# A change to a kernel

A Trainium2 kernel in raw Bass. Each change is traced through the code before it is run; then its result is given, and at the end why.

## The inputs

From the reference program:

~~~python
kernel_name = 'mk_gnn_preln_d2_gnn_r8_231b46'
~~~

The reference program's inputs, by name, type and shape:

~~~text
x: float32 [12500, 128]
src: int32 [412500]
dst: int32 [412500]
edge_attr_16: float32 [412500, 16]
edge_weight: float32 [412500]
L0_gnn_eW1: float32 [272, 128]
L0_gnn_eb1: float32 [128]
L0_gnn_eW2: float32 [128, 128]
L0_gnn_eb2: float32 [128]
L0_gnn_nW1: float32 [256, 128]
L0_gnn_nb1: float32 [128]
L0_gnn_nW2: float32 [128, 128]
L0_gnn_nb2: float32 [128]
L1_gnn_W0: float32 [128, 64]
L1_gnn_b0: float32 [64]
L1_gnn_W1: float32 [128, 64]
L1_gnn_b1: float32 [64]
L1_gnn_fc0: float32 [64, 1]
L1_gnn_bf0: float32 [1]
L1_gnn_fc1: float32 [64, 1]
L1_gnn_bf1: float32 [1]
~~~

## The kernel

This version passes the check below. Parts that the changes do not touch are left out, as marked.

~~~python
from contextlib import ExitStack
import concourse.bass as bass
from concourse import mybir
P = 128
D = 128
DE = 16
FO = 64
IN_WORDS = 20
W_IN, DST_IN = 16, 17
WORDS = 32
PART_WORDS = 3 * DE // 2
W_AT, LO_AT, DST_AT = 24, 25, 26
STACK = 8 * DE
CH = 4
RING = 4
COLS = 16
EPS = 1e-5
def up(a, b):
    return (a + b - 1) // b * b
def wait(eng, s, value):
    if not isinstance(value, int) or value > 0:
        eng.wait_ge(s, value)
def looped(eng, steps, body):
    body(0)
    with eng.Fori(1, steps) as i:
        body(i)
def looped_to_last(eng, steps, body):
    body(0)
    with eng.Fori(1, steps - 1) as i:
# ... lines 30 to 43 stand in the diff
    STEPS = C // COLS
    HW = NB // 4 * COLS
    assert HW <= 512 and NB % 8 == 0 and C % (2 * COLS) == 0 and CHUNKS % RING == 0 and NB < STEPS
    recs = nc.dram_tensor("recs", [SLOTS, WORDS], f32).ap()
    dst_tab = nc.dram_tensor("dst_tab", [NB * P, 3 * D], bf16).ap()
    node_dr = nc.dram_tensor("node_dr", [NB * P, 2 * D], f32).ap()
    blk_dr = nc.dram_tensor("blk_dr", [GC * P], i32).ap()
    hop_tab = nc.dram_tensor("hop_tab", [NB * P, 2 * FO], f32).ap()
    x1_dr = nc.dram_tensor("x1_dr", [NB * P, D], f32).ap()
    hop2_tab = nc.dram_tensor("hop2_tab", [NB * P, FO + 1], f32).ap()
    ctx = ExitStack()
    with ctx:
        def sb(name, shape, dt=f32, stack=ctx):
            return stack.enter_context(nc.sbuf_tensor(name, shape, dt))
        def sem(name):
            return ctx.enter_context(nc.semaphore(name))
        big_a = sb("big_a", [P, NB, 3 * D // 2])
        big_b = sb("big_b", [P, NB, D])
        src_tab = big_a[:, :, :].bitcast(bf16).rearrange("p b (s f) -> p b s f", s=3)
        ident = sb("ident", [P, P])
        iota_n = sb("iota_n", [P, P])
        eps = sb("eps", [P, 1])
        blk_row = sb("blk_row", [1, GC * P], i32)
        def tile_blocks(eng, first, n):
            _, blocks = nc.values_load_multi_w_load_instructions(
                blk_row[0:1, bass.ds(first, n)], engines=[eng.engine], min_val=0, max_val=NB - 1,
                skip_runtime_bounds_check_because="the table was clamped to the blocks' numbers")
            return list(blocks)
        with ExitStack() as st:
            spare = big_b[:, :, :].rearrange("p b f -> p (b f)")
            at = [0]
            def from_spare(words):
                at[0] += words
                assert at[0] <= NB * D
                return spare[:, at[0] - words:at[0]]
            src_i = from_spare(C).bitcast(i32)
            lo = from_spare(C)
            cmp = from_spare(GC * NB).rearrange("p (c b) -> p c b", b=NB)
            base = from_spare(NB * COLS).rearrange("p (b c) -> p b c", c=COLS)
            hi = sb("hi", [P, C], bf16, stack=st)
            iota_b = sb("iota_b", [P, NB, COLS], bf16, stack=st)
# ... lines 85 to 88 left out
            hot = sb("hot", [P, 2, NB, COLS], bf16, stack=st)
            prod = sb("prod", [P, NB, COLS], stack=st)
# ... lines 91 to 109 left out
            stats = sb("stats", [P, 2, 6], stack=st)
            mv = sb("mv", [P, 2, 2], stack=st)
            sd = sb("sd", [P, 2], stack=st)
            rstd = sb("rstd", [P, 2], stack=st)
            nmr = sb("nmr", [P, 2], stack=st)
            ps = st.enter_context(nc.psum_tensor("ps1", [P, 8, 512], f32))
# ... lines 116 to 124 left out
            s_st, s_mv, s_sd, s_rs, s_nm = sem("n_stats"), sem("n_mean_var"), sem("n_std"), sem("n_rstd"), sem("n_shift")
# ... lines 126 to 145 left out
            def _(sp):
                sp.dma_start(src_i, src).then_inc(s_src, 16)
                sp.dma_start(wn[:, :], w_node).then_inc(s_w, 16)
                sp.dma_start(bn[:, :], b_node.partition_broadcast(P)).then_inc(s_w, 16)
# ... lines 150 to 153 left out
                def load(i):
                    for u in range(2):
                        wait(sp, s_built, (i * 2 + u - 1) * 4)
                        sp.dma_start(edge[:, u, :, :], e_v[:, bass.ds((i * 2 + u) * COLS, COLS), :]).then_inc(s_edge[u], 16)
# ... lines 158 to 193 left out
            def _(v):
# ... lines 195 to 208 left out
                def one_hot(n, u):
                    return v.tensor_tensor(hot[:, u, :, :], hi[:, bass.ds(n * COLS, COLS)].unsqueeze(1).to_broadcast([P, NB, COLS]),
                                           iota_b[:, :, :], ALU.is_equal)
# ... lines 212 to 235 left out
                def rank(i):
                    for u in range(2):
# ... lines 238 to 251 left out
                        v.tensor_copy(rec[:, u, :, LO_AT:LO_AT + 1], lo[:, bass.ds(n * COLS, COLS)].unsqueeze(2)).then_inc(s_built, 1)
                        v.wait_ge(s_rank, n + 1)
                        v.tensor_tensor(prod[:, :, :].rearrange("p (g b) c -> p g (b c)", g=4), hot[:, u, :, :].rearrange("p (g b) c -> p g (b c)", g=4),
                                        ps[:, 0:4, 0:HW], ALU.mult).then_inc(s_prod, 1)
                        v.wait_ge(s_prod, n + 1)
                        v.tensor_reduce(pos_f[:, u, :], prod[:, :, :].rearrange("p b c -> p c b"), AX.X, ALU.add).then_inc(s_red, 1)
                        v.wait_ge(s_red, n + 1)
                        v.tensor_copy(pos[:, u, :], pos_f[:, u, :]).then_inc(s_pos, 1)
                def node(i):
                    v.wait_ge(s_x, i * 16 + 16)
                    for t in range(2):
                        v.bn_stats(stats[:, t, :], xn[:, t, :]).then_inc(s_st, 1)
                    v.wait_ge(s_st, i * 2 + 2)
                    v.sem_inc(s_turn_v, 1)
                    for t in range(2):
                        v.bn_aggr(mv[:, t, :], stats[:, t, :]).then_inc(s_mv, 1)
                    v.wait_ge(s_sd, i + 1)
                    v.reciprocal(rstd[:, :], sd[:, :]).then_inc(s_rs, 1)
                    v.wait_ge(s_rs, i + 1)
                    v.scalar_tensor_tensor(out=nmr[:, :], in0=mv[:, :, 0], scalar=-1.0, in1=rstd[:, :],
                                           op0=ALU.mult, op1=ALU.mult).then_inc(s_nm, 1)
                    wait(v, s_nst, i * 32)
                    v.wait_ge(s_h, i * 2 + 2)
                    v.tensor_tensor(node_st[:, :, 1, :], xn[:, :, :], h[:, :, :], ALU.add).then_inc(s_ev, 1)
                    v.wait_ge(s_mm, i + 1)
                    v.tensor_tensor(tmp[:, :, :, :].rearrange("p t s f -> p t (s f)"), ps[:, 5:7, 0:2 * D],
                                    bn[:, 0:2 * D].unsqueeze(1).to_broadcast([P, 2, 2 * D]), ALU.add).then_inc(s_ev, 1)
                    v.tensor_tensor(node_st[:, :, 0, :], ps[:, 5:7, 2 * D:3 * D],
                                    bn[:, 2 * D:3 * D].unsqueeze(1).to_broadcast([P, 2, D]), ALU.add).then_inc(s_ev, 1)
# ... lines 281 to 291 left out
            def _(act):
                act.wait_ge(s_eps, 1)
                def node(i):
                    wait(act, s_ev, i * 3)
                    act.dma_start(xn[:, :, :], x_v[:, bass.ds(i * 2, 2), :]).then_inc(s_x, 16)
                    act.wait_ge(s_mv, i * 2 + 2)
                    act.activation(sd[:, :], mv[:, :, 1], ACT.Sqrt, bias=eps[:, :]).then_inc(s_sd, 1)
                    act.wait_ge(s_nm, i + 1)
                    for t in range(2):
                        act.activation(h[:, t, :], xn[:, t, :], ACT.Relu, bias=nmr[:, t:t + 1], scale=rstd[:, t:t + 1]).then_inc(s_h, 1)
                    act.wait_ge(s_tp, i + 1)
                    act.activation(hT[:, :, :].rearrange("p a b -> p (a b)"), ps[:, 4, 0:2 * P], ACT.Copy).then_inc(s_hT, 1)
                    act.wait_ge(s_nsp, i * 10 + 10)
                    act.sem_inc(s_turn_a, 1)
                    act.wait_ge(s_ev, i * 3 + 3)
                    act.dma_start(tab_v[:, bass.ds(i * 2, 2), :], dst_st[:, :, :, :].rearrange("p t s f -> p t (s f)")).then_inc(s_nst, 16)
                    act.dma_start(nod_v[:, bass.ds(i * 2, 2), :], node_st[:, :, :, :].rearrange("p t s f -> p t (s f)")).then_inc(s_nst, 16)
# ... lines 309 to 311 left out
            def _(pe):
                pe.wait_ge(s_c, 6)
                pe.wait_ge(s_id, 1)
                def quarter(u, g):
                    return hot[:, u, g * NB // 4:(g + 1) * NB // 4, :].rearrange("p b c -> p (b c)")
                for g in range(4):
                    last = pe.matmul(ps[:, g, 0:HW], ones[:, :], zero[:, :], start=True, stop=False, skip_group_check=True)
                last.then_inc(s_used, 2)
                with pe.Fori(0, STEPS // 2) as i:
                    for u in range(2):
                        pe.wait_ge(s_hot, i * 2 + u + 1)
                        for g in range(4):
                            last = pe.matmul(ps[:, g, 0:HW], ones[:, :], quarter(u, g), start=False, stop=False, skip_group_check=True)
                        last.then_inc(s_used, 1)
                pe.wait_ge(s_base, 1)
                for g in range(4):
                    pe.matmul(ps[:, g, 0:HW], ident[:, :], base[:, g * NB // 4:(g + 1) * NB // 4, :].rearrange("p b c -> p (b c)"),
                              start=True, stop=False, skip_group_check=True)
                pe.wait_ge(s_w, 32)
                def rank(i):
                    for u in range(2):
                        n = i * 2 + u
                        pe.wait_ge(s_hot2, n + 1)
                        wait(pe, s_prod, n)
                        for g in range(4):
                            pe.matmul(ps[:, g, 0:HW], rest[:, :], quarter(1 - u, g), start=False, stop=False, skip_group_check=True)
                            last = pe.matmul(ps[:, g, 0:HW], below[:, :], quarter(u, g), start=False, stop=False, skip_group_check=True)
                        last.then_inc(s_rank, 1)
                def node(i):
                    pe.wait_ge(s_h, i * 2 + 2)
                    for t in range(2):
                        last = pe.transpose(ps[:, 4, t * P:(t + 1) * P], h[:, t, :], ident[:, :])
                    last.then_inc(s_tp, 1)
                    pe.wait_ge(s_hT, i + 1)
                    wait(pe, s_ev, i * 3)
                    for t in range(2):
                        last = pe.matmul(ps[:, 5 + t, 0:3 * D], hT[:, t, :], wn[:, :], start=True, stop=True)
                    last.then_inc(s_mm, 1)
                with_nodes(pe, rank, node)
        with ExitStack() as st:
            w_f = sb("w_f", [P, 2, D], stack=st)
            w_part = sb("w_part", [P, 3, 2, D], bf16, stack=st)
            we = sb("we", [P, D], bf16, stack=st)
            w2 = sb("w2", [P, D], stack=st)
            b2 = sb("b2", [P, CH, D], bf16, stack=st)
            ones = sb("ones_l0", [P, P], bf16, stack=st)
            ident_b = sb("ident_b", [P, P], bf16, stack=st)
            rec = sb("rec_l0", [P, RING, CH, WORDS], stack=st)
            gat = sb("gat_l0", [P, RING, CH, 3, D], bf16, stack=st)
            dup = sb("dup", [P, 2, CH, STACK], bf16, stack=st)
            hot = sb("hot_l0", [P, RING, CH, P], stack=st)
            hot_b = sb("hot_b", [P, 2, CH, P], bf16, stack=st)
            hotT = sb("hotT", [P, 2, CH * P], bf16, stack=st)
            featT = sb("featT", [STACK, 2, CH * P], bf16, stack=st)
            hid = sb("hid", [P, 2, CH * P], stack=st)
            msg = sb("msg", [P, 2, CH * D], stack=st)
            ps = st.enter_context(nc.psum_tensor("ps2", [P, 8, 512], f32))
            hotT_ps = [ps[:, c, 0:256].bitcast(bf16) for c in range(2)]
            featT_ps = [ps[:, 7, 256 * c:256 * c + 256].bitcast(bf16) for c in range(2)]
            PRE1, PRE2, SUMS = 2, 3, 4
            s_w, s_zero, s_wp = sem("e_weights"), sem("e_zeroed"), sem("e_weight_parts")
            s_rec = [sem(f"e_rec{r}") for r in range(RING)]
            s_gat = [sem(f"e_gathered{r}") for r in range(RING)]
            s_hot, s_tp, s_cp, s_z = sem("e_hot"), sem("e_transposed"), sem("e_copied"), sem("e_pre1")
            s_hid, s_mp, s_m, s_ag, s_add = sem("e_hid"), sem("e_pre2"), sem("e_msg"), sem("e_tile_sums"), sem("e_added")
            s_turn, s_load_turn = sem("e_turn"), sem("e_load_turn")
            rec_v = recs.rearrange("(k t p) w -> k p t w", t=CH, p=P)
            ZEROED = 4 + 6 + 1
            HOTS = 5
            block = st.enter_context(nc.Block())
            @block.sync
            def _(sp):
                sp.dma_start(w_f[:, 0, :], w_edge).then_inc(s_w, 16)
                sp.dma_start(w_f[:, 1, :], e_b2.partition_broadcast(P)).then_inc(s_w, 16)
                sp.dma_start(w2[:, :], e_w2).then_inc(s_w, 16)
                def load(i, r):
                    k = i * RING + r
                    wait(sp, s_tp, k - RING + 1)
                    sp.sem_inc(s_load_turn, 1)
                    wait(sp, s_gat[r], i * (16 * CH))
                    sp.dma_start(rec[:, r, :, :], rec_v[bass.ds(k, 1), :, :, :].rearrange("k p t w -> (k p) t w")).then_inc(s_rec[r], 16)
                looped(sp, CHUNKS // RING, lambda i: [load(i, r) for r in range(RING)])
            @block.gpsimd
            def _(pool):
                def gather(i, r):
                    k = i * RING + r
                    pool.wait_ge(s_rec[r], i * 16 + 16)
                    pool.sem_inc(s_turn, 1)
                    if not isinstance(i, int) or i > 0:
                        pool.wait_ge(s_z, k - RING + 1)
                        pool.sem_inc(s_turn, 1)
                    for t in range(CH):
                        pool.indirect_dma_start(gat[:, r, t, :, :].rearrange("p s f -> p (s f)"), None, dst_tab,
                                                bass.IndirectOffsetOnAxis(ap=rec[:, r, t, DST_AT:DST_AT + 1].bitcast(i32), axis=0)).then_inc(s_gat[r], 16)
                looped(pool, CHUNKS // RING, lambda i: [gather(i, r) for r in range(RING)])
            @block.vector
            def _(v):
# ... lines 409 to 412 left out
                begun(v.memset(dup[:, :, :, :], 0.0))
                begun(v.memset(b2[:, :, :], 0.0))
                begun(v.memset(ones[:, :], 1.0))
                begun(v.tensor_copy(ident_b[:, :], ident[:, :]))
                v.wait_ge(s_zero, 4)
                def one_hot(k, i, r):
                    v.wait_ge(s_rec[r], i * 16 + 16)
                    wait(v, s_ag, k - RING + 1)
                    v.tensor_tensor(hot[:, r, :, :], rec[:, r, :, LO_AT:LO_AT + 1].to_broadcast([P, CH, P]),
                                    iota_n[:, :].unsqueeze(1).to_broadcast([P, CH, P]), ALU.is_equal).then_inc(s_hot, 1)
                    wait(v, s_tp, k - 1)
                    parts = rec[:, r, :, 0:PART_WORDS].bitcast(bf16)
                    for at, n in ((0, 3), (4, 2), (6, 1)):
                        v.tensor_copy(dup[:, r % 2, :, at * DE:(at + n) * DE], parts[:, :, 0:n * DE]).then_inc(s_hot, 1)
                    v.wait_ge(s_hot, k * HOTS + 1)
                    v.tensor_copy(hot_b[:, r % 2, :, :], hot[:, r, :, :]).then_inc(s_hot, 1)
                def add(k, r, blocks):
                    v.wait_ge(s_ag, k + 1)
                    for t in range(CH):
                        into = big_b[:, bass.ds(blocks[t], 1), :].rearrange("p a f -> p (a f)")
                        wait(v, s_add, k * CH + t)
                        v.tensor_tensor(into, into, ps[:, SUMS + r % 2, t * D:(t + 1) * D], ALU.add).then_inc(s_add, 1)
                def chunk(i):
                    first, last = isinstance(i, int) and i == 0, isinstance(i, int) and i > 0
                    skip = CH if first else 0
# ... lines 438 to 445 stand in the diff
                v.wait_ge(s_w, 48)
                for s in range(3):
                    v.tensor_copy(w_part[:, s, :, :], w_f[:, :, :]).then_inc(s_wp, 1)
                    v.wait_ge(s_wp, 2 * s + 1)
                    v.tensor_tensor(w_f[:, :, :], w_f[:, :, :], w_part[:, s, :, :], ALU.subtract).then_inc(s_wp, 1)
                    v.wait_ge(s_wp, 2 * s + 2)
                for s, (a, b) in enumerate(((0, 64), (64, 96), (96, 128))):
                    begun(v.tensor_copy(we[a:b, :], w_part[a:b, s, 0, :]))
# ... lines 454 to 459 stand in the diff
            def _(act):
                def copies(k, r):
                    act.wait_ge(s_tp, k + 1)
                    act.activation(hotT[:, r % 2, :], hotT_ps[r % 2], ACT.Copy).then_inc(s_cp, 1)
                    act.activation(featT[:, r % 2, :], featT_ps[r % 2], ACT.Copy).then_inc(s_cp, 1)
                def silu_msg(k, r):
                    act.wait_ge(s_mp, k + 1)
                    wait(act, s_ag, k - 1)
                    act.activation(msg[:, r % 2, :], ps[:, PRE2, :], ACT.Silu).then_inc(s_m, 1)
                def silu_hid(k, r):
# ... lines 470 to 482 stand in the diff
                pe.wait_ge(s_w, 48)
                pe.wait_ge(s_zero, ZEROED)
                def transposes(k, r):
                    pe.wait_ge(s_hot, k * HOTS + HOTS)
                    for t in range(CH):
                        pe.transpose(hotT_ps[r % 2][:, t * P:(t + 1) * P], hot_b[:, r % 2, t, :], ident_b[:, :])
                    for t in range(CH):
                        last = pe.transpose(featT_ps[r % 2][:, t * P:(t + 1) * P], dup[:, r % 2, t, :], ident_b[:, :])
                    last.then_inc(s_tp, 1)
# ... lines 492 to 504 stand in the diff
                def pre2(k, r):
                    pe.wait_ge(s_hid, k + 1)
                    pe.matmul(ps[:, PRE2, :], ones[:, :], b2[:, :, :].rearrange("p t f -> p (t f)"), start=True, stop=False, skip_group_check=True)
                    for t in range(CH):
                        last = pe.matmul(ps[:, PRE2, t * D:(t + 1) * D], hid[:, r % 2, t * P:(t + 1) * P], w2[:, :], start=False, stop=True,
                                         skip_group_check=True)
                    last.then_inc(s_mp, 1)
                def sums(k, r):
                    pe.wait_ge(s_m, k + 1)
                    wait(pe, s_add, (k - 1) * CH)
                    for t in range(CH):
                        last = pe.matmul(ps[:, SUMS + r % 2, t * D:(t + 1) * D], hot[:, r, t, :], msg[:, r % 2, t * D:(t + 1) * D],
# ... lines 517 to 553 stand in the diff
            s_pe, s_t, s_u1, s_u2 = sem("u_products"), sem("u_copied"), sem("u_part"), sem("u_silu")
            s_x1, s_st, s_mv, s_rs, s_nm, s_h2, s_hop = (sem("u_x1"), sem("u_stats"), sem("u_mean_var"), sem("u_rstd"),
                                                         sem("u_shift"), sem("u_h2"), sem("u_hop"))
            s_turn2, s_sd2, s_turn_v2 = sem('u_turn'), sem('u_std'), sem('u_turn_v')
            s_xa = sem("u_x1_part")
            s_out = [sem("u_stored0"), sem("u_stored1")]
            nod_v = node_dr.rearrange("(b p) f -> p b f", p=P)
            x1_v = x1_dr.rearrange("(b p) f -> p b f", p=P)
# ... lines 562 to 564 left out
            def _(sp):
                sp.dma_start(wu[:, :], w_update).then_inc(s_w, 16)
                sp.dma_start(bu[:, :], n_b2.partition_broadcast(P)).then_inc(s_w, 16)
                def quads(i):
                    for u in range(2):
                        wait(sp, s_x1, (i * 2 + u) - 1)
                        sp.dma_start(nd[:, u, :, :], nod_v[:, bass.ds(i * 8 + 4 * u, 4), :]).then_inc(s_nd[u], 16)
                looped(sp, NQ // 2, quads)
            @block.gpsimd
            def _(pool):
                def quads(i):
                    for u in range(2):
                        n = i * 2 + u
                        pool.wait_ge(s_x1, n + 1)
                        pool.sem_inc(s_turn2, 1)
                        pool.dma_start(x1_v[:, bass.ds(i * 8 + 4 * u, 4), :], x1[:, u, :, :]).then_inc(s_out[u], 16)
                        pool.wait_ge(s_hop, n + 1)
                        pool.sem_inc(s_turn2, 1)
                        pool.dma_start(hop_v[:, bass.ds(i * 8 + 4 * u, 4), :], hop[:, u, :, :]).then_inc(s_out[u], 16)
# ... lines 584 to 667 stand in the diff
                rec = sb(name + "_rec", [P, RING, CH, WORDS], stack=st)
                gat = sb(name + "_gat", [P, RING, CH, 2 * FO + 4], stack=st)
                hot = sb(name + "_hot", [P, RING, CH, P], stack=st)
                ps = st.enter_context(nc.psum_tensor(name + "_ps", [P, 8, 512], f32))
                s_rec = [sem(f"{name}_recs{r}") for r in range(RING)]
                s_gat = [sem(f"{name}_gathered{r}") for r in range(RING)]
                s_hot, s_ag, s_add, s_zero, s_turn = (sem(name + "_hots"), sem(name + "_group_sums"), sem(name + "_added"),
                                                      sem(name + "_zeroed"), sem(name + "_turn"))
                s_load_turn = sem(name + "_load_turn")
                rec_v = recs.rearrange("(k t p) w -> k p t w", t=CH, p=P)
                def bank(r, t):
                    return ps[:, 2 * r + t // 2, t % 2 * 256:t % 2 * 256 + cols]
                block = st.enter_context(nc.Block())
                @block.sync
                def _(sp):
                    def load(i, r):
                        k = i * RING + r
                        wait(sp, s_hot, (k - RING + 1) * CH)
                        sp.sem_inc(s_load_turn, 1)
                        wait(sp, s_gat[r], i * (16 * CH))
                        sp.dma_start(rec[:, r, :, :], rec_v[bass.ds(k, 1), :, :, :].rearrange("k p t w -> (k p) t w")).then_inc(s_rec[r], 16)
                    looped(sp, CHUNKS // RING, lambda i: [load(i, r) for r in range(RING)])
                @block.gpsimd
                def _(pool):
                    if ones_at is not None:
                        pool.memset(gat[:, :, :, ones_at:ones_at + 1], 1.0).then_inc(s_zero, 1)
                    def gather(i, r):
                        k = i * RING + r
                        pool.wait_ge(s_rec[r], i * 16 + 16)
                        pool.sem_inc(s_turn, 1)
                        if not isinstance(i, int) or i > 0:
                            pool.wait_ge(s_ag, k - RING + 1)
                            pool.sem_inc(s_turn, 1)
                        for t in range(CH):
                            pool.indirect_dma_start(gat[:, r, t, 0:width], None, table,
                                                    bass.IndirectOffsetOnAxis(ap=rec[:, r, t, DST_AT:DST_AT + 1].bitcast(i32), axis=0)).then_inc(s_gat[r], 16)
                    looped(pool, CHUNKS // RING, lambda i: [gather(i, r) for r in range(RING)])
                @block.vector
                def _(v):
                    v.memset(into_tile, 0.0).then_inc(s_zero, 1)
                    v.wait_ge(s_zero, 2 if ones_at is not None else 1)
                    def one_hot(k, i, r):
                        v.wait_ge(s_rec[r], i * 16 + 16)
                        wait(v, s_ag, k - RING + 1)
                        for t in range(CH):
                            v.tensor_scalar(hot[:, r, t, :], iota_n[:, :], rec[:, r, t, LO_AT:LO_AT + 1], rec[:, r, t, W_AT:W_AT + 1],
                                            ALU.is_equal, ALU.mult).then_inc(s_hot, 1)
                    def add(k, r, blocks):
                        v.wait_ge(s_ag, k + 1)
                        for t in range(CH):
                            into = into_tile[:, bass.ds(blocks[t], 1), :].rearrange("p a f -> p (a f)")
                            wait(v, s_add, k * CH + t)
                            v.tensor_tensor(into, into, bank(r, t), ALU.add).then_inc(s_add, 1)
                    def chunk(i):
# ... lines 722 to 732 left out
                def _(pe):
                    pe.wait_ge(s_zero, 2 if ones_at is not None else 1)
                    def sums(i, r):
                        k = i * RING + r
                        pe.wait_ge(s_hot, k * CH + CH)
                        pe.wait_ge(s_gat[r], i * (16 * CH) + 16 * CH)
                        wait(pe, s_add, (k - RING + 1) * CH)
                        for t in range(CH):
                            last = pe.matmul(bank(r, t), hot[:, r, t, :], gat[:, r, t, 0:cols], start=True, stop=True)
                        last.then_inc(s_ag, 1)
# ... lines 743 to 754 left out
        with ExitStack() as st:
# ... lines 756 to 767 left out
            s_w, s_x, s_g, s_gs, s_out = sem("o_weights"), sem("o_x1"), sem("o_gate"), sem("o_sigmoid"), sem("o_stored")
# ... lines 769 to 774 left out
            def _(sp):
                sp.dma_start(bh[:, :, :].rearrange("p a b -> p (a b)"), b_hop.partition_broadcast(P)).then_inc(s_w, 16)
                sp.dma_start(fcs[:, :, :].rearrange("p a b -> p (a b)"), fc.partition_broadcast(P)).then_inc(s_w, 16)
                sp.dma_start(bfs[:, :], bf.partition_broadcast(P)).then_inc(s_w, 16)
                def tiles(i):
                    wait(sp, s_res, i * 2)
                    sp.dma_start(xr[:, :, :], x1_v[:, bass.ds(i * BL, BL), :]).then_inc(s_x, 16)
                    sp.wait_ge(s_res, i * 2 + 2)
                    sp.dma_start(out_v[:, bass.ds(i * BL, BL), :], res[:, :, :]).then_inc(s_out, 16)
                looped(sp, NT, tiles)
                sp.wait_ge(s_out, NT * 16)
            @block.vector
            def _(v):
                v.wait_ge(s_w, 48)
                def tiles(i):
                    v.wait_ge(s_x, i * 16 + 16)
                    for hop in range(2):
# ... lines 792 to 808 left out
                        v.tensor_reduce(gate[:, :], z[:, :, :], AX.X, ALU.add).then_inc(s_g, 1)
                        v.wait_ge(s_gs, n + 1)
                        link(v.scalar_tensor_tensor(out=z[:, :, :], in0=y[:, :, :], scalar=0.0, in1=gate[:, :].unsqueeze(2).to_broadcast([P, BL, FO]),
                                                    op0=ALU.min, op1=ALU.mult))
                        v.scalar_tensor_tensor(out=z[:, :, :], in0=y[:, :, :], scalar=0.0, in1=z[:, :, :],
                                               op0=ALU.max, op1=ALU.add).then_inc(s_rows, 1)
                        v.wait_ge(s_rows, n + 1)
                        if hop == 0:
                            wait(v, s_out, i * 16)
                        v.tensor_tensor(res[:, :, hop * FO:(hop + 1) * FO], z[:, :, :], xr[:, :, hop * FO:(hop + 1) * FO],
                                        ALU.add).then_inc(s_res, 1)
                looped(v, NT, tiles)
            @block.scalar
            def _(act):
                act.wait_ge(s_w, 48)
                def tiles(i):
                    for hop in range(2):
                        act.wait_ge(s_g, i * 2 + hop + 1)
                        act.activation(gate[:, :], gate[:, :], ACT.Sigmoid, bias=bfs[:, hop:hop + 1]).then_inc(s_gs, 1)
                looped(act, NT, tiles)
def kernel(x, src, dst, edge_attr_16, edge_weight, L0_gnn_eW1, L0_gnn_eb1, L0_gnn_eW2, L0_gnn_eb2, L0_gnn_nW1,
# ... lines 830 to 835 left out
    x, src, dst, attr, weight = map(np.asarray, (x, src, dst, edge_attr_16, edge_weight))
    eW1, nW1 = np.asarray(L0_gnn_eW1), np.asarray(L0_gnn_nW1)
    n, e = x.shape[0], src.shape[0]
# ... lines 839 to 842 left out
    src_pad[:e] = src
    edges = np.zeros((P * cols, IN_WORDS), np.float32)
    edges[:e, :DE] = attr
    edges[:e, W_IN] = weight
    edges.view(np.int32)[:e, DST_IN] = dst
    row = lambda *parts: np.concatenate([np.asarray(p).reshape(-1) for p in parts])
    ins = {
        "x": x_pad, "src": src_pad.reshape(P, cols), "edges": edges,
        "w_node": np.concatenate([eW1[:D], eW1[D:2 * D], nW1[:D]], axis=1),
        "b_node": row(L0_gnn_eb1, np.zeros(D, np.float32), L0_gnn_nb1),
        "w_edge": np.tile(eW1[2 * D:], (P // DE, 1)), "e_w2": np.asarray(L0_gnn_eW2),
        "e_b2": row(L0_gnn_eb2),
        "w_update": np.concatenate([nW1[D:], np.asarray(L0_gnn_nW2), np.asarray(L1_gnn_W0), np.asarray(L1_gnn_W1)], axis=1),
        "n_b2": row(L0_gnn_nb2), "b_hop": row(L1_gnn_b0, L1_gnn_b1), "fc": row(L1_gnn_fc0, L1_gnn_fc1),
        "bf": row(L1_gnn_bf0, L1_gnn_bf1),
    }
    ins = {k: np.ascontiguousarray(v) for k, v in ins.items()}
# ... lines 860 to 865 stand in the diff
~~~

## The check

Each version is built for the chip and then run in the instruction-level simulator with its race detector on. The run must end, and the outputs must be finite and agree with the reference within bounds. A version can fail by a data race, a semaphore race, a deadlock, NaN or inf, wrong values, a read of memory that it has not written, or a refusal by the build. The simulator fills memory that was never written with NaN and refuses most reads of bytes that still belong to an earlier tile.

## Change 1, to the kernel above

~~~diff
--- before.py
+++ after.py
@@ -30,14 +30,14 @@
         body(i)
     body(steps - 1)
 def sizes(n_nodes, n_edges):
-    return up(n_nodes + 1, 8 * P) // P, up(up(n_edges, P) // P, 2 * COLS)
-def gnn(nc, x, src, edges, w_node, b_node, w_edge, e_w2, e_b2, w_update, n_b2, b_hop, fc, bf, out):
+    return up(n_nodes + P, 8 * P) // P, up(up(n_edges, P) // P, 2 * COLS)
+def gnn(nc, n_nodes, n_edges, x, src, edges, w_node, b_node, w_edge, e_w2, e_b2, w_update, n_b2, b_hop, fc, bf, out):
     f32, bf16, i32 = mybir.dt.float32, mybir.dt.bfloat16, mybir.dt.int32
     ALU, ACT, AX = mybir.AluOpType, mybir.ActivationFunctionType, mybir.AxisListType
     NB = x.shape[0] // P
     C = src.shape[1]
-    SLOTS = up(P * C + NB * (P - 1), RING * CH * P)
-    TILES = SLOTS // P
+    TILES = up((n_edges + up(n_nodes, P) // P * (P - 1)) // P, RING * CH)
+    SLOTS = TILES * P + up(P * C - n_edges, RING * CH * P)
     GC = up(TILES, P) // P
     CHUNKS = TILES // CH
     NQ = NB // 4
@@ -438,8 +438,8 @@
                     blocks = [None] * skip + tile_blocks(v, i * (RING * CH) - CH + skip, RING * CH - skip)
                     for r in range(RING):
                         k = i * RING + r
-                        if not (last and r == RING - 1):
-                            one_hot(k + 1, i + (r + 1) // RING, (r + 1) % RING)
+                        if not (last and r >= RING - 2):
+                            one_hot(k + 2, i + (r + 2) // RING, (r + 2) % RING)
                         if not (first and r == 0):
                             add(k - 1, (r - 1) % RING, blocks[r * CH:(r + 1) * CH])
                 one_hot(0, 0, 0)
@@ -454,6 +454,7 @@
                     begun(v.tensor_copy(b2[32 * s:32 * s + 1, :, :], w_part[32 * s:32 * s + 1, s, 1:2, :].to_broadcast([1, CH, D])))
                 begun(v.memset(big_b[:, :, :], 0.0))
                 v.wait_ge(s_zero, ZEROED)
+                one_hot(1, 0, 1)
                 looped_to_last(v, CHUNKS // RING, chunk)
                 add(CHUNKS - 1, RING - 1, tile_blocks(v, (CHUNKS - 1) * CH, CH))
             @block.scalar
@@ -470,13 +471,16 @@
                     act.wait_ge(s_z, k + 1)
                     act.activation(hid[:, r % 2, :], ps[:, PRE1, :], ACT.Silu).then_inc(s_hid, 1)
                 def chunk(i):
+                    last = isinstance(i, int) and i > 0
                     for r in range(RING):
                         k = i * RING + r
-                        copies(k, r)
+                        if not (last and r == RING - 1):
+                            copies(k + 1, (r + 1) % RING)
                         if not (isinstance(k, int) and k == 0):
                             silu_msg(k - 1, (r - 1) % RING)
                         silu_hid(k, r)
-                looped(act, CHUNKS // RING, chunk)
+                copies(0, 0)
+                looped_to_last(act, CHUNKS // RING, chunk)
                 silu_msg(CHUNKS - 1, RING - 1)
             @block.tensor
             def _(pe):
@@ -492,13 +496,11 @@
                 def pre1(k, i, r, blocks):
                     pe.wait_ge(s_cp, k * 2 + 2)
                     pe.matmul(ps[:, PRE1, :], we[:, :], featT[:, r % 2, :], start=True, stop=False, skip_group_check=True)
+                    pe.wait_ge(s_gat[r], i * (16 * CH) + 16 * CH)
                     for t in range(CH):
                         for s in range(3):
                             pe.matmul(ps[:, PRE1, t * P:(t + 1) * P], src_tab[:, bass.ds(blocks[t], 1), s, :].rearrange("p a f -> p (a f)"),
                                       hotT[:, r % 2, t * P:(t + 1) * P], start=False, stop=False, skip_group_check=True)
-                    pe.wait_ge(s_gat[r], i * (16 * CH) + 16 * CH)
-                    for t in range(CH):
-                        for s in range(3):
                             last = pe.matmul(ps[:, PRE1, t * P:(t + 1) * P], gat[:, r, t, s, :], ident_b[:, :],
                                              start=False, stop=(s == 2), skip_group_check=True)
                     last.then_inc(s_z, 1)
@@ -517,37 +519,40 @@
                                          start=True, stop=True)
                     last.then_inc(s_ag, 1)
                 def chunk(i):
+                    last = isinstance(i, int) and i > 0
                     blocks = tile_blocks(pe, i * (RING * CH), RING * CH)
                     for r in range(RING):
                         k = i * RING + r
                         first = isinstance(k, int) and k == 0
-                        transposes(k, r)
+                        if not (last and r == RING - 1):
+                            transposes(k + 1, (r + 1) % RING)
                         if not first:
                             pre2(k - 1, (r - 1) % RING)
                         pre1(k, i, r, blocks[r * CH:(r + 1) * CH])
                         if not first:
                             sums(k - 1, (r - 1) % RING)
-                looped(pe, CHUNKS // RING, chunk)
+                transposes(0, 0)
+                looped_to_last(pe, CHUNKS // RING, chunk)
                 pre2(CHUNKS - 1, RING - 1)
                 sums(CHUNKS - 1, RING - 1)
         with ExitStack() as st:
             wu = sb("wu", [P, 3 * D], stack=st)
             bu = sb("bu", [P, D], stack=st)
             nd = sb("nd", [P, 2, 4, 2 * D], stack=st)
-            sums0 = sb("sums0", [P, 4, D], stack=st)
-            t1 = sb("t1", [P, 4, P], stack=st)
-            u1 = sb("u1", [P, 4, D], stack=st)
-            u2 = sb("u2", [P, 4, D], stack=st)
-            t2 = sb("t2", [P, 4, P], stack=st)
+            sums0 = sb("sums0", [P, 2, 4, D], stack=st)
+            t1 = sb("t1", [P, 2, 4, P], stack=st)
+            u1 = sb("u1", [P, 2, 4, D], stack=st)
+            u2 = sb("u2", [P, 2, 4, D], stack=st)
+            t2 = sb("t2", [P, 2, 4, P], stack=st)
             x1 = sb("x1", [P, 2, 4, D], stack=st)
-            h2 = sb("h2", [P, 4, D], stack=st)
-            t3 = sb("t3", [P, 4, P], stack=st)
+            h2 = sb("h2", [P, 2, 4, D], stack=st)
+            t3 = sb("t3", [P, 2, 4, P], stack=st)
             hop = sb("hop", [P, 2, 4, D], stack=st)
-            stats = sb("stats2", [P, 4, 6], stack=st)
-            mv = sb("mv2", [P, 4, 2], stack=st)
-            sd = sb("sd2", [P, 4], stack=st)
-            rstd = sb("rstd2", [P, 4], stack=st)
-            nmr = sb("nmr2", [P, 4], stack=st)
+            stats = sb("stats2", [P, 2, 4, 6], stack=st)
+            mv = sb("mv2", [P, 2, 4, 2], stack=st)
+            sd = sb("sd2", [P, 2, 4], stack=st)
+            rstd = sb("rstd2", [P, 2, 4], stack=st)
+            nmr = sb("nmr2", [P, 2, 4], stack=st)
             ps = st.enter_context(nc.psum_tensor("ps3", [P, 8, 512], f32))
             s_w = sem("u_weights")
             s_nd = [sem("u_nodes0"), sem("u_nodes1")]
@@ -584,84 +589,105 @@
                 looped(pool, NQ // 2, quads)
                 for u in range(2):
                     pool.wait_ge(s_out[u], NQ // 2 * 32)
+            def after(i, steps, step, u):
+                return i * (2 * steps) + (2 * step + u + 1)
+            def bank(u, b):
+                return ps[:, 4 * u + b, :].rearrange("p (t f) -> p t f", t=4)
             @block.vector
             def _(v):
                 v.wait_ge(s_w, 32)
-                def quads(i):
+                def pair(i):
+                    for u in range(2):
+                        v.wait_ge(s_nd[u], i * 16 + 16)
+                        v.wait_ge(s_pe, after(i, 6, 1, u))
+                        v.tensor_tensor(u1[:, u, :, :], bank(u, 1), nd[:, u, :, 0:D], ALU.add).then_inc(s_u1, 1)
+                    for u in range(2):
+                        v.wait_ge(s_pe, after(i, 6, 3, u))
+                        wait(v, s_out[u], i * 32)
+                        v.tensor_tensor(x1[:, u, :, :], bank(u, 3), nd[:, u, :, D:2 * D], ALU.add).then_inc(s_xa, 1)
                     for u in range(2):
                         n = i * 2 + u
-                        v.wait_ge(s_nd[u], i * 16 + 16)
-                        v.wait_ge(s_pe, n * 6 + 2)
-                        v.tensor_tensor(u1[:, :, :], ps[:, 1, :].rearrange("p (t f) -> p t f", t=4), nd[:, u, :, 0:D], ALU.add).then_inc(s_u1, 1)
-                        v.wait_ge(s_pe, n * 6 + 4)
-                        wait(v, s_out[u], i * 32)
-                        v.tensor_tensor(x1[:, u, :, :], ps[:, 3, :].rearrange("p (t f) -> p t f", t=4), nd[:, u, :, D:2 * D], ALU.add).then_inc(s_xa, 1)
                         v.wait_ge(s_xa, n + 1)
                         v.tensor_tensor(x1[:, u, :, :], x1[:, u, :, :], bu[:, :].unsqueeze(1).to_broadcast([P, 4, D]), ALU.add).then_inc(s_x1, 1)
+                    for u in range(2):
+                        n = i * 2 + u
                         v.wait_ge(s_x1, n + 1)
                         for t in range(4):
-                            v.bn_stats(stats[:, t, :], x1[:, u, t, :]).then_inc(s_st, 1)
-                        v.wait_ge(s_st, n * 4 + 4)
-                        v.sem_inc(s_turn_v2, 1)
+                            v.bn_stats(stats[:, u, t, :], x1[:, u, t, :]).then_inc(s_st, 1)
+                    v.wait_ge(s_st, i * 8 + 8)
+                    v.sem_inc(s_turn_v2, 1)
+                    for u in range(2):
                         for t in range(4):
-                            v.bn_aggr(mv[:, t, :], stats[:, t, :]).then_inc(s_mv, 1)
-                        v.wait_ge(s_sd2, n + 1)
-                        v.reciprocal(rstd[:, :], sd[:, :]).then_inc(s_rs, 1)
-                        v.wait_ge(s_rs, n + 1)
-                        v.scalar_tensor_tensor(out=nmr[:, :], in0=mv[:, :, 0], scalar=-1.0, in1=rstd[:, :],
-                                               op0=ALU.mult, op1=ALU.mult).then_inc(s_nm, 1)
-                        v.wait_ge(s_pe, n * 6 + 6)
-                        v.tensor_copy(hop[:, u, :, :], ps[:, 5, :].rearrange("p (t f) -> p t f", t=4)).then_inc(s_hop, 1)
-                looped(v, NQ // 2, quads)
+                            v.bn_aggr(mv[:, u, t, :], stats[:, u, t, :]).then_inc(s_mv, 1)
+                    v.wait_ge(s_sd2, i + 1)
+                    v.reciprocal(rstd[:, :, :], sd[:, :, :]).then_inc(s_rs, 1)
+                    v.wait_ge(s_rs, i + 1)
+                    v.scalar_tensor_tensor(out=nmr[:, :, :], in0=mv[:, :, :, 0], scalar=-1.0, in1=rstd[:, :, :],
+                                           op0=ALU.mult, op1=ALU.mult).then_inc(s_nm, 1)
+                    for u in range(2):
+                        v.wait_ge(s_pe, after(i, 6, 5, u))
+                        v.tensor_copy(hop[:, u, :, :], bank(u, 1)).then_inc(s_hop, 1)
+                looped(v, NQ // 2, pair)
             @block.scalar
             def _(act):
-                def quads(i):
+                def copied(i, u, step, into, b):
+                    act.wait_ge(s_pe, after(i, 6, step, u))
+                    act.activation(into[:, u, :, :], bank(u, b), ACT.Copy).then_inc(s_t, 1)
+                def pair(i):
+                    for u in range(2):
+                        act.activation(sums0[:, u, :, :], big_b[:, bass.ds(i * 8 + 4 * u, 4), :], ACT.Copy).then_inc(s_t, 1)
+                    for u in range(2):
+                        copied(i, u, 0, t1, 0)
                     for u in range(2):
                         n = i * 2 + u
-                        act.activation(sums0[:, :, :], big_b[:, bass.ds(n * 4, 4), :], ACT.Copy).then_inc(s_t, 1)
-                        act.wait_ge(s_pe, n * 6 + 1)
-                        act.activation(t1[:, :, :].rearrange("p t n -> p (t n)"), ps[:, 0, :], ACT.Copy).then_inc(s_t, 1)
                         act.wait_ge(s_u1, n + 1)
-                        act.activation(u2[:, :, :], u1[:, :, :], ACT.Silu).then_inc(s_u2, 1)
-                        act.wait_ge(s_pe, n * 6 + 3)
-                        act.activation(t2[:, :, :].rearrange("p t n -> p (t n)"), ps[:, 2, :], ACT.Copy).then_inc(s_t, 1)
-                        act.wait_ge(s_mv, n * 4 + 4)
-                        act.activation(sd[:, :], mv[:, :, 1], ACT.Sqrt, bias=eps[:, :]).then_inc(s_sd2, 1)
-                        act.wait_ge(s_nm, n + 1)
+                        act.activation(u2[:, u, :, :], u1[:, u, :, :], ACT.Silu).then_inc(s_u2, 1)
+                    for u in range(2):
+                        copied(i, u, 2, t2, 2)
+                    act.wait_ge(s_mv, i * 8 + 8)
+                    act.activation(sd[:, :, :], mv[:, :, :, 1], ACT.Sqrt, bias=eps[:, :]).then_inc(s_sd2, 1)
+                    act.wait_ge(s_nm, i + 1)
+                    for u in range(2):
                         for t in range(4):
-                            act.activation(h2[:, t, :], x1[:, u, t, :], ACT.Relu, bias=nmr[:, t:t + 1],
-                                           scale=rstd[:, t:t + 1]).then_inc(s_h2, 1)
-                        act.wait_ge(s_pe, n * 6 + 5)
-                        act.activation(t3[:, :, :].rearrange("p t n -> p (t n)"), ps[:, 4, :], ACT.Copy).then_inc(s_t, 1)
-                looped(act, NQ // 2, quads)
+                            act.activation(h2[:, u, t, :], x1[:, u, t, :], ACT.Relu, bias=nmr[:, u, t:t + 1],
+                                           scale=rstd[:, u, t:t + 1]).then_inc(s_h2, 1)
+                    for u in range(2):
+                        copied(i, u, 4, t3, 0)
+                looped(act, NQ // 2, pair)
             @block.tensor
             def _(pe):
                 pe.wait_ge(s_w, 32)
-                def transposed(bank, rows):
+                def transposed(u, b, rows):
                     for t in range(4):
-                        last = pe.transpose(ps[:, bank, t * P:(t + 1) * P], rows(t), ident[:, :])
+                        last = pe.transpose(bank(u, b)[:, t, :], rows[:, u, t, :], ident[:, :])
                     last.then_inc(s_pe, 1)
-                def products(bank, lhsT, w):
+                def products(u, b, lhsT, w):
                     for t in range(4):
-                        last = pe.matmul(ps[:, bank, t * D:(t + 1) * D], lhsT[:, t, :], wu[:, w * D:(w + 1) * D], start=True, stop=True)
+                        last = pe.matmul(bank(u, b)[:, t, :], lhsT[:, u, t, :], wu[:, w * D:(w + 1) * D], start=True, stop=True)
                     last.then_inc(s_pe, 1)
-                def quads(i):
+                def pair(i):
+                    for u in range(2):
+                        pe.wait_ge(s_t, after(i, 4, 0, u))
+                        transposed(u, 0, sums0)
                     for u in range(2):
                         n = i * 2 + u
-                        pe.wait_ge(s_t, n * 4 + 1)
-                        transposed(0, lambda t: sums0[:, t, :])
-                        pe.wait_ge(s_t, n * 4 + 2)
-                        products(1, t1, 0)
+                        pe.wait_ge(s_t, after(i, 4, 1, u))
+                        wait(pe, s_hop, n - 1)
+                        products(u, 1, t1, 0)
+                    for u in range(2):
+                        n = i * 2 + u
                         pe.wait_ge(s_u2, n + 1)
-                        transposed(2, lambda t: u2[:, t, :])
-                        pe.wait_ge(s_t, n * 4 + 3)
-                        products(3, t2, 1)
-                        pe.wait_ge(s_h2, n * 4 + 4)
-                        transposed(4, lambda t: h2[:, t, :])
-                        pe.wait_ge(s_t, n * 4 + 4)
-                        wait(pe, s_hop, n)
-                        products(5, t3, 2)
-                looped(pe, NQ // 2, quads)
+                        transposed(u, 2, u2)
+                    for u in range(2):
+                        pe.wait_ge(s_t, after(i, 4, 2, u))
+                        products(u, 3, t2, 1)
+                    for u in range(2):
+                        pe.wait_ge(s_h2, i * 8 + 4 * u + 4)
+                        transposed(u, 0, h2)
+                    for u in range(2):
+                        pe.wait_ge(s_t, after(i, 4, 3, u))
+                        products(u, 1, t3, 2)
+                looped(pe, NQ // 2, pair)
         def hop_pass(name, table, width, ones_at, into_tile):
             cols = into_tile.shape[2]
             with ExitStack() as st:
@@ -860,6 +886,6 @@
     nc = bacc.Bacc("TRN2", target_bir_lowering=False, num_devices=1)
     args = [nc.dram_tensor("in_" + k, v.shape, mb.dt.from_np(v.dtype), kind="ExternalInput").ap() for k, v in ins.items()]
     out = nc.dram_tensor("out", (blocks * P, D), mb.dt.float32, kind="ExternalOutput").ap()
-    gnn(nc, *args, out)
+    gnn(nc, n, e, *args, out)
     r = run(nc, [{"in_" + k: v for k, v in ins.items()}], core_ids=[0])
     return r.results[0]["out"][:n]
~~~

### Trace

1. The diff in order.
- `sizes`/`gnn`: NB, `TILES`, `SLOTS` and the DRAM shapes `recs` and `blk_dr`.
- Vector `chunk`: one-hots run two chunks ahead (`hot`, `dup`, `hot_b`, `s_hot`), with `one_hot(1, 0, 1)` in the prologue.
- Scalar `chunk`: `copies(k + 1)` instead of `copies(k)`, touching `hotT`, `featT`, `s_cp`, PSUM banks 0, 1 and 7.
- `pre1`: the `s_gat` wait moves up and the two matmul loops merge into bank 2.
- Tensor `chunk`: `transposes(k + 1)` instead of `transposes(k)`, touching banks 0, 1, 7 and `s_tp`.
- Update phase: buffers gain a `u` axis; banks become `4u + b`; `s_pe`, `s_t`, `s_st`, `s_mv`, `s_sd2`, `s_nm`, `s_hop` are recounted.
- Call: passes `n, e`.

2. Sizes. Each block of real edges rounds up to 128, so the real slots are at most `n_edges + blocks * 127`. That slot count is a multiple of 128, hence the floor by P loses nothing. Rounding `TILES` to 16 gives CHUNKS divisible by 4. The added tail `up(P * C - n_edges, ...)` holds the padding edges, and `n_nodes + P` provides a whole spare block for them. The lines that choose the padding's `src` and build the table are left out, so that placement stays unproved rather than faulted.

3. Do the vector's earlier one-hots overwrite live data? `one_hot(k+2)` waits `s_ag >= k-1`, meaning sums through k-2 are done; `hot[(k+2)%4]` was last read by `sums(k-2)`. `dup` and `hot_b` slot k%2 were last read by `transposes(k)`, and `wait(v, s_tp, k - 1)` with k+2 becomes `s_tp >= k+1`, which includes it. For `rec`, load k waits `s_tp >= k-3`; transposes of k-4 have finished, and these waited for all five hots of k-4. These three rings hold.

4. Can the new order lock up? For middle k=5, PE issues transposes(6), pre2(4), pre1(5), sums(4). Vector issued one_hot(6) in its trip 4, before add(3). It needs `s_ag >= 3`, sums(2), issued in PE trip 3, and `s_tp >= 5`, transposes(4), also in PE trip 3. ACT trip 5 issues copies(6), silu_msg(4), silu_hid(5); pre2(4) needs silu_hid(4) from trip 4. In the last body, one_hot is dropped for r=2 and 3, transposes and copies for r=3. Indices end at CHUNKS-1. No cycle appears.

5. SBUF side of the copies: `copies(k+1)` writes `hotT[(k+1)%2]`, last read by `pre1(k-1)`. ACT waits `s_tp >= k+2`; transposes(k+1) sit behind pre1(k-1) in PE order, and the Trainium skill's TensorE page says MATMULs complete in program order. That orders the write.

6. PSUM side. The views are `hotT_ps = [ps[:, c, 0:256]...]`, banks 0 and 1, and `featT_ps = [ps[:, 7, 256 * c:256 * c + 256]...]`, both halves of bank 7. Same half first: transposes(k+1) overwrite half (k+1)%2, last read by copies(k-1); pre1(k-1) waited `s_cp >= 2k`, so that read is finished. The opposite half needs its own question: what orders ACT's read of `featT_ps[k%2]` against PE's write of `featT_ps[(k+1)%2]` in the same bank?

7. Start-up by hand. PE issues transposes(0) when `s_hot >= 5`, raising `s_tp` to 1. ACT's copies(0) waits `s_tp >= 1` and reads bank 0, then bank 7 words 0..255. PE goes on to `chunk(0)`: `tile_blocks`, then transposes(1), whose only wait is `s_hot >= 10`. Those hots come from `one_hot(1, 0, 1)`: its waits are `s_rec[1] >= 16`, none on `s_ag` (value -2), none on `s_tp` (value 0), and its own hot count. None depends on copies(0). transposes(1) therefore write bank 7 words 256..511 with copies(0) unordered beside them.

8. Middle trip k=5. Before transposes(6), the last `s_cp` wait on PE was in pre1(4): `s_cp >= 10`, copies(4). The `s_hot >= 35` wait reaches one_hot(6), which waited `s_tp >= 5` and `s_ag >= 3`. sums(3), already passed on PE, waited `s_m >= 4`, silu_msg(3), issued in ACT trip 4 after copies(5). Does this close the pair? ACT trip 4 is copies(5), silu_msg(3), silu_hid(4). PE trip 4 is transposes(5), pre2(3), pre1(4), sums(3), and sums(3) indeed waits for silu_msg(3), which ACT completes after copies(5) in its strict FIFO. So in the middle, copies(5) is before transposes(6).

9. That corrects the general suspicion in step 6: for k >= 1, sums(k-1) precede the next trip. Checking k=1: PE trip 0 has `first` true, so it has neither pre2 nor sums; it is transposes(1), pre1(0). Trip 1 starts transposes(2) after pre1(0), which waited `s_cp >= 2`, copies(0) only. ACT trip 0 is copies(1), silu_hid(0). transposes(2) wait `s_hot >= 15`, one_hot(2), which needs `s_tp >= 1`. Nothing waits for copies(1), so copies(1) reading bank 7 half 1 also overlaps transposes(2) writing half 0. For k=2, sums(0) waits silu_msg(0), behind copies(2) in ACT trip 1, which precedes transposes(3). The hole is therefore exactly chunks 0 and 1, on each build.

10. Is overlap merely theoretical? `one_hot(1)` follows the memset of `big_b` on vector, whereas one_hot(0) came before it. But PE waits `s_zero >= ZEROED`, which includes that memset, before transposes(0). one_hot(1) takes several vector operations, so copies(0) may finish first in time; no semaphore says so. For copies(1) against transposes(2), one_hot(2) is launched early as well, after `s_tp >= 1`, while PE passes pre1(0). The disjoint columns do not help: the Trainium skill's PSUM page treats TensorE write and ScalarE read of one bank and quadrant as a collision even at disjoint columns, and asks for guarding by bank.

11. `pre1` merged: bank 2 is started by the `we` product, then everything accumulates with `start=False`; each column group still gets three source and three gathered products. Pre2(k-1) waits `s_hid >= k`, protecting PRE1 from overwrite.

12. Update phase. `s_t` per pair: sums0 1,2; t1 3,4; t2 5,6; t3 7,8, matching `after(i,4,step,u)`. `s_pe` runs 1..12 likewise. Bank `4u+1` is reused for t3 products after u1 was read (through u2), and next pair waits `s_hop >= n-1`: n=2 needs 1, n=3 needs 2. Bank `4u` reuse for h2 follows ACT's t1 copy through `s_h2`. nd loads need `s_x1 >= n-1`, enough for slot n-2. `sd`, `mv`, `nmr` chains close through `s_sd2` and `s_nm`. SBUF growth here is about 14 KiB in a scope following the larger edge scope; no limit is evidenced.

13. Weighing: data rings, counts and progress all hold. The one fault is bank 7, shared by both feature transposes, left unordered between ACT copies(0)/(1) and PE transposes(1)/(2). It arises in the edge phase, before the update phase. The forecast is a PSUM bank race; the residual doubt is whether the detector judges by ordering or by actual overlap in time.

Verdict before the run: it fails with a data race (chance of passing: 17 in 100).

### Result

The version failed with a data race.

~~~text
PsumBankConflict: PSUM bank conflict (core 0): PE WRITE(ps2) and the earlier Activation READ(ps2) both use PSUM bank 7, partitions 0-31, and nothing orders them: the earlier instruction is Activation instruction #366 and engine PE is only synchronized with Activation instructions through #364.
Prior Instruction I-1852 : ACT Activation out=[dt.bfloat16@featT_set:[[1024, 128], [1, 512]]] in=[dt.bfloat16@ps2_set+7168:[[8192, 128], [1, 512]], 0, 1, 0] func=ActivationFunctionType.Copy  update:S[e_copied]++1
Current Instruction I-2018 :  PE Matmult out=[dt.bfloat16@ps2_set+7680:[[8192, 128], [1, 128]]] in=[dt.bfloat16@ident_b_set:[[128, 128], [1, 128]], dt.bfloat16@dup_set+512:[[1024, 128], [1, 128]]] start_tensor_calc=True stop_tensor_calc=True is_transpose=True tile_size=(128, 128) tile_position=(0, 0) 
~~~

## Trying a fix

Step 7 found this: Activation's read at ps2_set+7168 is copies(0), PE's write at +7680 is transposes(1), both in bank 7. Step 9 adds copies(1) against transposes(2). PE needs `s_cp` at 2k before each feature transpose; waiting there leaves the hotT transposes early.

~~~diff
--- before.py
+++ after.py
@@ -491,4 +491,5 @@
                     for t in range(CH):
                         pe.transpose(hotT_ps[r % 2][:, t * P:(t + 1) * P], hot_b[:, r % 2, t, :], ident_b[:, :])
+                    wait(pe, s_cp, k * 2)
                     for t in range(CH):
                         last = pe.transpose(featT_ps[r % 2][:, t * P:(t + 1) * P], dup[:, r % 2, t, :], ident_b[:, :])
~~~

The wait puts both activations of copies(k-1) before the bank 7 writes of transposes(k). Those copies need only transposes(k-1), already issued on PE, so no cycle forms. The next `s_cp` increments wait for `s_tp` raised after this wait, so the count is safe. The traced rings and the update phase recount cleanly. Doubt remains over the left-out lines that place padding edges and fill `recs` under the new sizes. Chance of passing: 85 in 100.

The patched version passed the check.

The pass confirms that awaiting `s_cp` at 2k before the feature transposes orders bank 7; the patched version was not run on a chip. It cures the fault and gives up only the overlap of the feature transposes of chunks 1 and 2 with the preceding copies, since later pairs were ordered already. "need only transposes(k-1)" is false: from k = 3, copies(k-1) also queue behind silu_hid(k-3), which waits for pre1(k-3), earlier on PE. Separate banks per parity could instead be tried.

## Why change 1 failed

The deciding rule is the PSUM page's, in the Trainium skill: a TensorE write and a ScalarE read of one bank and quadrant must be ordered, disjoint columns included. If the two overlap on a chip, it reports PSUM_COLLISION and the read can return wrong data.

Before the change, `transposes(k)` followed `pre1(k - 1)` on PE, which had waited for `s_cp` >= 2k, so both copies of k-1 were finished.

The trace in hindsight. Steps 6, 7 and 9 decided it, and they hold: the shared bank, the start-up pair that was reported, and the second pair, `copies(1)` against `transposes(2)`, which was not. Step 8 holds too and limits the hole to start-up. Step 12 slips on a point that decides nothing: the edge scope was the larger only before the change. Its tensors take 42.75 KiB per partition, and those of the update scope now take about 46 KiB. The result settles the doubt of step 13: the checker objects to missing order ("nothing orders them"). The patched version keeps the new sizes of step 2 and passes on the drawn inputs; where the padding goes still rests on left-out lines.

To carry over. When a producer is moved one chunk ahead of the wait that used to precede it, check every PSUM bank shared by both parities, not just each half, and walk the first two chunks separately, because waits that order the steady state may be absent there.
